# A change to a kernel

A Trainium2 kernel in Tile. Each change is traced through the code before it is run; then its result is given, and at the end why.

## The inputs

From the reference program:

~~~python
kernel_name = 'mk_adj_preln_d4_adj_512_17d222'
~~~

The reference program's inputs, by name, type and shape:

~~~text
x: float32 [128, 64, 512]
adj: float32 [128, 64, 64]
nodemask: float32 [128, 64]
L0_gnn_Wqk: float32 [512, 1024]
L0_gnn_Wv: float32 [512, 512]
L1_gnn_Wq_w: float32 [512, 512]
L1_gnn_Wq_b: float32 [512]
L1_gnn_Wk_w: float32 [512, 512]
L1_gnn_Wk_b: float32 [512]
L1_gnn_Wv_w: float32 [512, 512]
L1_gnn_Wv_b: float32 [512]
L2_gnn_Wq: float32 [512, 512]
L2_gnn_bq: float32 [512]
L2_gnn_Wk: float32 [512, 512]
L2_gnn_bk: float32 [512]
L2_gnn_Wv: float32 [512, 512]
L2_gnn_bv: float32 [512]
L2_gnn_Wo: float32 [512, 512]
L2_gnn_bo: float32 [512]
L3_gnn_Wv: float32 [512, 512]
L3_gnn_bv: float32 [512]
L3_gnn_aw: float32 [1024, 1]
L3_gnn_ab: float32 [1]
L3_gnn_Wk: float32 [3, 512, 512]
L3_gnn_bk: float32 [3, 512]
~~~

## The kernel

This version passes the check below. Parts that the changes do not touch are left out, as marked.

~~~python
from contextlib import ExitStack
import concourse.bass as bass
import concourse.tile as tile
from concourse import mybir
from concourse.masks import make_identity
from concourse._compat import with_exitstack
FP = mybir.dt.float32
AF = mybir.ActivationFunctionType
ALU = mybir.AluOpType
AX = mybir.AxisListType
P = 128
N = 64
D = 512
K = D // P
H = 8
TT = 2
T = TT * P
F = D // 2
EPS = 1e-5
@with_exitstack
def kernel_body(ctx: ExitStack, tc: tile.TileContext, a: dict, out: bass.AP):
    nc = tc.nc
    x_d, adj_d, adjT_d = a["x"], a["adj"], a["adjT"]
    n_tok = x_d.shape[0]
    n_blk = n_tok // T
    const = ctx.enter_context(tc.tile_pool(name="const", bufs=1))
    wpool = ctx.enter_context(tc.tile_pool(name="weights", bufs=1))
    big = ctx.enter_context(tc.tile_pool(name="big", bufs=2))
    med = ctx.enter_context(tc.tile_pool(name="med", bufs=3))
    snap = ctx.enter_context(tc.tile_pool(name="snap", bufs=2))
    small = ctx.enter_context(tc.tile_pool(name="small", bufs=3))
    ps_tr = ctx.enter_context(tc.tile_pool(name="ps_tr", bufs=2, space=bass.MemoryType.PSUM))
    ps_mm = ctx.enter_context(tc.tile_pool(name="ps_mm", bufs=4, space=bass.MemoryType.PSUM))
    ps_sc = ctx.enter_context(tc.tile_pool(name="ps_sc", bufs=2, space=bass.MemoryType.PSUM))
    def tokens(ap):
        return ap.rearrange("(t p) d -> p t d", p=P)
    def rows(b: int):
        return slice(b * T, (b + 1) * T)
    def load_x(b: int, source, stage: int):
        x = big.tile([P, TT, D], FP, tag="x", name=f"x{stage}_{b}", bufs=5)
        nc.sync.dma_start(x, tokens(source))
        return x
    def load_adjT(b: int, stage: int):
        adjT = med.tile([P, TT, N], FP, tag="adjT", name=f"adjT{stage}_{b}")
        nc.sync.dma_start(adjT, tokens(adjT_d[rows(b), :]))
        return adjT
    def load_adjq(b: int):
        adjq = med.tile([P, TT, 2, N], FP, tag="adjq", name=f"adjq_{b}")
        aq = adj_d[rows(b), :].rearrange("(t g q) j -> q t g j", g=2, q=N)
        for g in range(2):
            nc.sync.dma_start(adjq[g * N : (g + 1) * N], aq)
        return adjq
    B11, B21, B22, T1, T2, T4, T3 = range(7)
    quarters = ((B11, T3), (B21, B22))
    def slot(place: int, name: str):
        return wpool.tile([P, 7, 2, F], FP, tag=f"w{place}", name=name)
    sums_of_weights = ((T1, T3, B11), (T2, B22, T1), (T4, B21, T2), (T3, B22, T3))
    def formed(w, engine):
        for to, x, y in sums_of_weights:
            last = engine.tensor_tensor(w[:, to], w[:, x], w[:, y], ALU.subtract)
        return last
    chores = []
    def later(w):
        chores.extend((w, s) for s in sums_of_weights)
    def chore(n: int = 1):
        with tc.issue_after(behind[0].ins):
            for _ in range(min(n, len(chores))):
                w, (to, x, y) = chores.pop(0)
                nc.gpsimd.tensor_tensor(w[:, to], w[:, x], w[:, y], ALU.subtract)
    def fetched(name: str, place: int, queue):
        w = slot(place, name)
        for i in range(2):
            for j in range(2):
                queue.dma_start(
                    w[:, quarters[i][j]],
                    a[name][i * F : (i + 1) * F, j * F : (j + 1) * F].rearrange(
                        "(k p) o -> p k o", p=P
                    ),
                )
        return w
    def weight(name: str, place: int, queue):
        w = fetched(name, place, queue)
        formed(w, nc.gpsimd)
        return w
    def column(name: str):
        c = const.tile([P, K], FP, tag=name, name=name)
        nc.sync.dma_start(c, a[name])
        return c
    def row(name: str):
        r = const.tile([P, D], FP, tag=name, name=name)
        nc.sync.dma_start(r, a[name].to_broadcast([P, D]))
        return r
    def factor(ap, which: str, layer: int, queue):
        w = slot({"q": 4, "k": 5}[which], f"{which}_{layer}").rearrange("p s k o -> p (s k o)")
        w = [w[:, k * D : (k + 1) * D] for k in range(7)]
        for k in range(K):
            queue.dma_start(w[k], ap[k * P : (k + 1) * P, :])
        return w
    f0 = [
        factor(a["L0_Wqk"][:, i * D : (i + 1) * D], c, 0, queue)
        for i, (c, queue) in enumerate((("q", nc.scalar), ("k", nc.sync)))
    ]
    first = load_x(0, x_d[rows(0), :], 0), load_adjT(0, 0)
    mcol = const.tile([P, n_tok // P], FP, tag="mcol", name="mcol")
# ... lines 105 to 108 left out
    ident = const.tile([P, P], FP, tag="ident", name="ident")
    make_identity(nc, ident)
    ones_bd = const.tile([P, P], FP, tag="ones_bd", name="ones_bd")
    nc.gpsimd.memset(ones_bd, 0.0)
    eye = const.tile([P, N], FP, tag="eye", name="eye")
    for g in range(2):
        h = slice(g * N, (g + 1) * N)
        nc.vector.memset(ones_bd[h, h], 1.0)
        nc.vector.tensor_copy(eye[h, :], ident[h, h])
    neghalf = const.tile([P, TT], FP, tag="neghalf", name="neghalf")
    nc.gpsimd.memset(neghalf, -0.5)
    behind_norm = {}
    def norm(x, name: str):
        stats = small.tile([P, TT, 6], FP, tag="stats", name=f"stats_{name}")
        mv = small.tile([P, TT, 2], FP, tag="mv", name=f"mv_{name}")
# ... lines 124 to 126 left out
        ve = small.tile([P, TT], FP, tag="ve", name=f"ve_{name}")
        nc.vector.tensor_scalar(ve, mv[:, :, 1], EPS, None, ALU.add)
        rstd = small.tile([P, TT], FP, tag="rstd", name=f"rstd_{name}")
        by_rows = nc.gpsimd.tensor_tensor(rstd, ve, neghalf, ALU.pow)
        nmr = small.tile([P, TT], FP, tag="nmr", name=f"nmr_{name}")
# ... lines 132 to 134 left out
        behind_norm.setdefault(0, (by_rows, scaled))
        hs = []
        for t in range(TT):
            h = med.tile([P, D], FP, tag="h", name=f"h_{name}_{t}", bufs=6)
            hs.append(h)
            nc.scalar.activation(
                h, x[:, t, :], AF.Relu, bias=nmr[:, t : t + 1], scale=rstd[:, t : t + 1]
            )
        return hs
    def transposed(hs, name: str):
        hT = big.tile([P, K, T], FP, tag="hT", name=f"hT_{name}")
        for t, h in enumerate(hs):
            pt = ps_tr.tile([P, K, P], FP, tag="tr", name=f"tr_{name}_{t}")
            for k in range(K):
                nc.tensor.transpose(pt[:, k, :], h[:, k * P : (k + 1) * P], ident)
            ht = hT[:, :, t * P : (t + 1) * P]
            if t % 2:
                nc.scalar.copy(ht, pt)
            else:
                nc.vector.tensor_copy(ht, pt)
        return hT
    def norm_T(x, name: str):
        hs = norm(x, name)
        return hs, transposed(hs, name)
    kept_ab, kept_p = [None], [None]
    behind = [None]
    def sums(hT, name: str, places=("S", "S")):
        A11, A12, A21, A22 = (
            hT[:, j * 2 : (j + 1) * 2, i * P : (i + 1) * P] for i in range(2) for j in range(2)
        )
        (S1, S2), (S3, S4) = (
            (s[:, 0], s[:, 1])
            for s in (
                med.tile([P, 2, 2, P], FP, tag=tag, name=f"S{i}_{name}", bufs=6 if tag == "S" else 3)
                for i, tag in enumerate(places)
            )
        )
        nc.gpsimd.tensor_tensor(S1, A21, A22, ALU.add)
        nc.gpsimd.tensor_tensor(S2, S1, A11, ALU.subtract)
        nc.gpsimd.tensor_tensor(S4, A12, S2, ALU.subtract)
        behind[0] = nc.gpsimd.tensor_tensor(S3, A11, A21, ALU.subtract)
        return {1: (A11, B11), 4: (A22, T4), 5: (S1, T1), 6: (S2, T2),
                2: (A12, B21), 3: (S4, B22), 7: (S3, T3)}
    class Product:
        def __init__(self, name: str, feature_major: bool = False):
            self.name, self.feature_major = name, feature_major
            ab = ps_mm.tile([P, 2, F], FP, tag="mm", name=f"ab_{name}")
            dc = ps_mm.tile([P, 2, F], FP, tag="mm", name=f"dc_{name}")
            self.a, self.b, self.d, self.c = ab[:, 0], ab[:, 1], dc[:, 0], dc[:, 1]
            self.begun = set()
        def add(self, which: int, ops, w, last: bool = True):
# ... lines 186 to 190 left out
            for k in range(2):
                if self.feature_major:
                    for m in range(2):
                        nc.tensor.matmul(
                            dst[:, m * P : (m + 1) * P],
                            w[:, place, k, m * P : (m + 1) * P], left[:, k, :],
                            start=key not in self.begun, stop=last and k == 1, skip_group_check=True,
                        )
                        self.begun.add(key)
                else:
                    nc.tensor.matmul(
                        dst, left[:, k, :], w[:, place, k, :],
                        start=key not in self.begun, stop=last and k == 1, skip_group_check=True,
                    )
                    self.begun.add(key)
        def early(self, ops, w, which, last: bool = True):
            for i in which:
                self.add(i, ops, w, last)
        def temp(self, tag):
            return snap.tile([P, F], FP, tag=tag, name=f"{tag}_{self.name}")
        def first(self, ops, w, beside: bool = False):
            self.early(ops, w, (5, 1) if beside else (1, 6))
            if not beside:
                self.keep_ab()
        def second(self, ops, w, bias=None, beside: bool = False):
            self.early(ops, w, (6, 4) if beside else (5, 4))
            if beside:
                self.keep_ab()
            self.keep_dc(bias)
        def keep_ab(self):
            self.p1, self.u2 = self.temp("p1"), self.temp("u2")
            kept_p[0] = nc.scalar.copy(self.p1, self.a)
            self.kept = nc.vector.tensor_tensor(self.u2, self.b, self.p1, ALU.add)
            kept_ab[0] = self.kept
        def keep_dc(self, bias=None):
            self.p5, self.u3 = self.temp("p5"), self.temp("u3")
            if bias is None:
                nc.scalar.copy(self.p5, self.c)
            else:
                for m in range(2):
                    f = slice(m * P, (m + 1) * P)
                    nc.scalar.activation(
                        self.p5[:, f], self.c[:, f], AF.Identity, bias=bias[:, 2 + m : 3 + m]
                    )
        def late(self, ops, w, last: bool = True):
            for i in (2, 7, 3):
                self.add(i, ops, w, last)
        def store(self, y):
            nc.scalar.copy(y[:, 0, :F], self.a)
            nc.vector.tensor_tensor(self.u3, self.b, self.p1, ALU.add)
            nc.vector.tensor_tensor(y[:, 1, :F], self.d, self.u3, ALU.add)
            nc.vector.tensor_tensor(y[:, 0, F:], self.c, self.u2, ALU.add)
            nc.gpsimd.tensor_tensor(y[:, 1, F:], self.u3, self.p5, ALU.add)
# ... lines 244 to 266 left out
        def add_to(self, x):
            nc.gpsimd.tensor_tensor(x[:, 0, F:], self.u2, x[:, 0, F:], ALU.add)
            nc.gpsimd.tensor_tensor(x[:, 1, F:], self.p5, x[:, 1, F:], ALU.add)
            nc.vector.tensor_tensor(self.u3, self.b, self.p1, ALU.add)
            nc.vector.tensor_tensor(x[:, 0, :F], self.a, x[:, 0, :F], ALU.add)
            nc.vector.tensor_tensor(x[:, 1, :F], self.d, x[:, 1, :F], ALU.add)
            self.taken = nc.vector.tensor_tensor(x[:, 0, F:], self.c, x[:, 0, F:], ALU.add)
            nc.gpsimd.tensor_tensor(x[:, 1, F:], self.u3, x[:, 1, F:], ALU.add)
            behind[0] = nc.gpsimd.tensor_tensor(
                x[:, 1, :F], self.u3, x[:, 1, :F], ALU.add
            )
    def side_by_side(*parts, between=()):
        between = iter(between)
        made = []
        for ops, w, bias, store, name in parts:
            p = Product(name, bias is not None)
            p.first(ops, w, len(parts) > 1)
            if not made:
                for act in next(between, ()):
                    act()
            p.second(ops, w, bias, len(parts) > 1)
            made.append(p)
        for p, (ops, w, bias, store, name) in zip(made, parts):
            for act in next(between, ()):
                act()
            p.late(ops, w)
            store(p)
        for acts in between:
            for act in acts:
                act()
        return made
    def products(uT, vT, name: str):
        ps = ps_sc.tile([P, TT, N], FP, tag="sc", name=f"sc_{name}")
        for t in range(TT):
            for k in range(K):
                for g in range(2):
                    c = slice(t * P + g * N, t * P + (g + 1) * N)
                    nc.tensor.matmul(
                        ps[g * N : (g + 1) * N, t, :], uT[:, k, c], vT[:, k, c],
                        start=(k == 0), stop=(k == K - 1), skip_group_check=True,
                    )
        return ps
    half = [slice(g * N, (g + 1) * N) for g in range(2)]
    def neighbour_sums(ps, e, us):
        for t in range(TT):
            for g in range(2):
                nc.tensor.matmul(
                    ps[t][half[g ^ t]], e[half[g], t, :], us[t][half[g]], start=True, stop=True
                )
        return [(0, slice(0, P), slice(0, P))] + [(1, half[g], half[1 - g]) for g in range(2)]
    def graph_sums(e, cols: int, name: str):
        ps = ps_sc.tile([P, cols], FP, tag="sc", name=f"sm_{name}")
        nc.tensor.matmul(ps, ones_bd, e, start=True, stop=True)
        return ps
    def reciprocals(e, name: str):
        den = graph_sums(e.rearrange("p t i -> p (t i)"), TT * N, name)
        r = small.tile([P, TT, N], FP, tag="r", name=f"r_{name}", bufs=2)
        nc.vector.reciprocal(r.rearrange("p t i -> p (t i)"), den)
        return r
    def transpose_weights(*pairs):
        pts = [
            [
                pool.tile([P, K, P], FP, tag=tag, name=f"tw_{name}_{m}")
                for m, (pool, tag) in enumerate(places)
            ]
            for w, name, places, on_scalar, to in pairs
        ]
        for k in range(K):
            for (w, *_), mine in zip(pairs, pts):
                for m, pt in enumerate(mine):
                    nc.tensor.transpose(pt[:, k, :], w[k][:, m * P : (m + 1) * P], ident)
        last = [None, None]
        for m in range(K):
            for (_, _, _, on_scalar, to), mine in zip(pairs, pts):
                flat = mine[m].rearrange("p k i -> p (k i)")
                if m in on_scalar:
                    last[1] = nc.scalar.copy(to[m], flat)
                else:
                    last[0] = nc.vector.tensor_copy(to[m], flat)
        return last
    in_mm = ((ps_mm, "mm"),) * K
    elsewhere = ((ps_tr, "tr"), (ps_sc, "sc")) * 2
    def folded(aT, bT, layer: int, m, amid=lambda: None):
        for i in range(K):
            pm = ps_mm.tile([P, D], FP, tag="mm", name=f"pf_{layer}_{i}")
# ... lines 352 to 357 left out
            nc.vector.tensor_copy(m[:, quarters[i // 2][1], i % 2, :], pm[:, F:])
            if i == 1 - layer:
                with tc.issue_after(last.ins):
                    amid()
        return m
    def setup0():
        m = folded(*f0, 0, slot(0, "fold0"), lambda: turned(0))
        last = formed(m, nc.vector)
        msc = const.tile([P, n_tok // P], FP, tag="msc", name="msc")
        with tc.issue_after(behind_norm[0][1].ins):
            nc.vector.tensor_scalar(msc, mcol, -(float(D) ** -0.5), None, ALU.mult)
        return m, msc, last
    def setup1():
        qT, kT = (factor(a[f"L1_W{c}"], c, 1, nc.sync) for c in "qk")
        bias = big.tile([P, 2, P, K], FP, tag="v", name="b1qk")
        for i, n in enumerate(("L1_bq", "L1_bk")):
            nc.sync.dma_start(
                bias[:, i], a[n].rearrange("(o p) k -> o p k", o=1).to_broadcast([P, P, K])
            )
        w1v = fetched("L1_Wv", 3, nc.sync)
        yield
        rows = [med.tile([P, K, P], FP, tag="pT", name=f"b1_{i}", bufs=3) for i in range(2)]
        for i, r in enumerate(rows):
            nc.scalar.copy(r.rearrange("o k p -> o p k"), bias[:, i])
        rows = [r.rearrange("o k p -> o (k p)") for r in rows]
        yield
        u = const.tile([P, K], FP, tag="u1", name="u1")
        cc = small.tile([P, K], FP, tag="cc", name="c1", bufs=1)
        d = const.tile([P, 1], FP, tag="d1", name="d1")
        c1 = const.tile([P, 2, D + 1], FP, tag="u3", name="c1")[:, 0, :D]
        m = slot(2, "fold1")
        qt, kt = (
            f[K:] + [m[:, spare].rearrange("p k o -> p (k o)")]
            for f, spare in ((qT, T1), (kT, T2))
        )
        transpose_weights((qT, "q1", in_mm, range(K), qt))
        taken = transpose_weights((kT, "k1", elsewhere, (1, 3), kt))
        folded(kt, qt, 1, m, lambda: layer0_end(0, *softmax))
        formed(m, nc.gpsimd)
        with tc.issue_after(behind[0].ins):
            formed(w1v, nc.gpsimd)
        def dots(*sums):
            for to, x, by in sums:
                junk = med.tile([P, D], FP, tag="e2", name="bias1", bufs=3)
                nc.vector.scalar_tensor_tensor(
                    junk, x, 1.0, rows[by], ALU.mult, ALU.mult, accum_out=to
                )
        with tc.issue_after(taken[0].ins):
            dots((d, rows[0], 1))
            dots(*((u[:, k : k + 1], qT[k], 1) for k in range(K)))
            dots(*((cc[:, k : k + 1], kT[k], 0) for k in range(K)))
        crow = tc.dram_tile([1, D], FP, name="c1_row")
        nc.sync.dma_start(crow.rearrange("o (k p) -> p (o k)", p=P), cc)
        nc.sync.dma_start(c1, crow.to_broadcast([P, D]))
        w2 = [fetched(f"L2_W{c}", 4 + i, nc.sync) for i, c in enumerate("qk")]
        for w in w2:
            later(w)
        yield m, u, c1, d, w1v, w2
    def layer0(b: int, x, adjT, hs, hT, between, before):
        ops = sums(hT, f"0_{b}")
        gv = big.tile([P, 2, TT, D], FP, tag="qk", name=f"gv_{b}")
        am = small.tile([P, TT, N], FP, tag="am", name=f"am_{b}", bufs=2)
        with tc.issue_after(behind_norm[0][0].ins):
            nc.gpsimd.tensor_tensor(
                am,
                adjT,
                mcol[:, b * TT : (b + 1) * TT].unsqueeze(2).to_broadcast([P, TT, N]),
                ALU.mult,
            )
        before()
        pa = [
            pool.tile([P, D], FP, tag=tag, name=f"pa_{b}_{t}")
            for t, (pool, tag) in enumerate((
                ((ps_sc, "sc"), (ps_sc if b % 2 else ps_mm, "sc" if b % 2 else "mm"))
                if b else ((ps_tr, "tr"),) * 2
            ))
        ]
        aggs = [
            med.tile([P, D], FP, tag="agg", name=f"agg_{b}_{t}", bufs=2) for t in range(TT)
        ]
        for t, to, at in neighbour_sums(pa, am, hs):
            nc.scalar.copy(aggs[t][to], pa[t][at])
        parts = [
            (ops, m0, None, lambda p: p.store(gv[:, 0]), f"g0_{b}"),
            (ops, w0v, None, lambda p: p.store(gv[:, 1]), f"v0_{b}"),
        ]
        side_by_side(*parts[:: 1 if b else -1], between=between)
        w = small.tile([P, TT], FP, tag="w", name=f"w_{b}")
        for t in range(TT):
            nc.vector.scalar_tensor_tensor(
                aggs[t], gv[:, 0, t, :], msc[:, b * TT + t : b * TT + t + 1], aggs[t],
                ALU.mult, ALU.mult, accum_out=w[:, t : t + 1],
            )
        wd = small.tile([P, TT, N], FP, tag="e", name=f"wd_{b}")
        nc.vector.tensor_tensor(
            wd,
            eye.unsqueeze(1).to_broadcast([P, TT, N]),
            w.unsqueeze(2).to_broadcast([P, TT, N]),
            ALU.mult,
        )
        return x, gv, w, wd
    def layer0_end(b: int, x, gv, w, wd):
        wrow = graph_sums(wd.rearrange("p t i -> p (t i)"), TT * N, f"w_{b}")
        mn = small.tile([P, TT], FP, tag="mx0", name=f"mn0_{b}")
        nc.vector.tensor_reduce(
            mn, wrow.rearrange("p (t i) -> p t i", t=TT), AX.X, ALU.min
        )
        nc.vector.tensor_tensor(w, w, mn, ALU.subtract)
        tot = small.tile([P, TT], FP, tag="tot", name=f"tot_{b}")
        for t in range(TT):
            nc.scalar.activation(
                wd[:, t, :], wrow[:, t * N : (t + 1) * N], AF.Exp, bias=mn[:, t : t + 1],
                scale=-1.0, accum_out=tot[:, t : t + 1],
            )
        ex = small.tile([P, TT], FP, tag="ex", name=f"ex_{b}")
        nc.scalar.activation(ex, w, AF.Exp, scale=-1.0)
        att = small.tile([P, TT], FP, tag="att", name=f"att_{b}")
        nc.vector.reciprocal(att, tot)
        nc.vector.tensor_tensor(att, att, ex, ALU.mult)
        for t in range(TT):
            nc.vector.scalar_tensor_tensor(
                x[:, t, :], gv[:, 1, t, :], att[:, t : t + 1], x[:, t, :], ALU.mult, ALU.add
            )
    def layer1(b: int, x, adjT, hs, hT, between, before):
        m1, u1, c1, d1, w1v = made1[:5]
        ops = sums(hT, f"1_{b}")
        gT = big.tile([P, K, T], FP, tag="qk", name=f"gT_{b}")
        v = big.tile([P, TT, D], FP, tag="v", name=f"v1_{b}")
        _, of_v = side_by_side(
            (ops, m1, u1, lambda p: p.store_T(gT, u1), f"g1_{b}"),
            (ops, w1v, None, lambda p: p.store(v), f"v1_{b}"),
            between=between,
        )
        be = small.tile([P, TT], FP, tag="be", name=f"be_{b}")
        for t in range(TT):
            hc = med.tile([P, D], FP, tag="agg", name=f"hc_{b}_{t}", bufs=2)
            with tc.issue_after(of_v.kept.ins):
                nc.vector.scalar_tensor_tensor(
                    hc, hs[t], 1.0, c1, ALU.mult, ALU.mult, accum_out=be[:, t : t + 1]
                )
        nc.vector.tensor_scalar(be, be, d1, None, ALU.add)
        before()
        s = products(gT, hT, f"1_{b}")
        e = small.tile([P, TT, N], FP, tag="e", name=f"e1_{b}")
        for t in range(TT):
            nc.scalar.activation(e[:, t, :], s[:, t, :], AF.Exp, bias=be[:, t : t + 1])
        nc.vector.tensor_tensor(e, e, adjT, ALU.mult)
        return of_v, v, e
    def layer1_end(b: int, x, v, e, to):
        po = [ps_tr.tile([P, D], FP, tag="tr", name=f"po1_{b}_{t}") for t in range(TT)]
        pool, tag = (ps_mm, "mm") if b + 1 < n_blk else (ps_sc, "sc")
        den = [pool.tile([P, 1], FP, tag=tag, name=f"den1_{b}_{t}") for t in range(TT)]
        for t in range(TT):
            for g in range(2):
                nc.tensor.matmul(
                    den[t][half[g ^ t]], e[half[g], t, :], ones_bd[half[g], g * N : g * N + 1],
                    start=True, stop=True,
                )
        parts = neighbour_sums(po, e, [v[:, t, :] for t in range(TT)])
        r = small.tile([P, TT], FP, tag="r1", name=f"r1_{b}")
        for t in range(TT):
            nc.vector.reciprocal(r[:, t : t + 1], den[t])
        for t, out_at, at in parts:
            nc.vector.scalar_tensor_tensor(
                x[out_at, t, :], po[t][at], r[at, t : t + 1], x[out_at, t, :], ALU.mult, ALU.add
            )
        nc.sync.dma_start(tokens(to), x)
    hq = H // 2
    def setup2():
        bvc = const.tile([P, K], FP, tag="b2v", name="b2v")
        nc.sync.dma_start(bvc, a["L2_bv"].rearrange("o (k p) -> p (o k)", p=P))
        made = bvc, row("L2_bo"), fetched("L2_Wv", 0, nc.sync), fetched("L2_Wo", 1, nc.sync)
        for w in made[2:]:
            later(w)
        return made
    of_qk = {}
    def layer2_in(b: int, hT, between=()):
        with tc.issue_after((of_qk[b - 1][1].stored if b else behind[0]).ins):
            ops = sums(hT, f"2_{b}")
        qk = big.tile([P, 2, K, T], FP, tag="qk", name=f"qk_{b}")
        of_qk[b] = side_by_side(*(
            (ops, w, bias, lambda p, i=i, bias=bias: p.store_T(qk[:, i], bias), f"{'qk'[i]}2_{b}")
            for i, (w, bias) in enumerate(zip(made1[5], (b2q, b2k)))
        ), between=between)
        return qk, ops
    def values(b: int, ops):
        p = Product(f"v2_{b}")
        p.first(ops, made2[2])
        p.second(ops, made2[2])
        yield
        p.late(ops, made2[2])
        v = big.tile([P, TT, D], FP, tag="v", name=f"v2_{b}")
        p.store(v)
        yield v
    def layer2_scores(b: int, adjq, qk):
        ss = [
            ps_sc.tile([P, TT, hq // 2, 2, N], FP, tag="sc", name=f"s2_{b}_{o}") for o in range(2)
        ]
        for t in range(TT):
            for c in range(hq):
                for g in range(2):
                    tok = slice(t * P + g * N, t * P + (g + 1) * N)
                    for par in range(2):
                        f = slice(par * N, (par + 1) * N)
                        half = par ^ (c % 2)
                        nc.tensor.matmul(
                            ss[c % 2][half * N : (half + 1) * N, t, c // 2, g, :],
                            qk[f, 0, c, tok], qk[f, 1, c, tok],
                            start=True, stop=True,
                        )
        es = []
        for o in range(2):
            e = med.tile([P, TT, hq // 2, 2, N], FP, tag="e2", name=f"e2_{b}_{o}", bufs=3)
# ... lines 571 to 579 left out
            mx = small.tile([P, TT * hq], FP, tag="mx2", name=f"mx2_{b}_{o}")
# ... lines 581 to 584 left out
            nc.scalar.activation(e, e, AF.Exp, scale=0.25)
            es.append(e)
        return es
    def layer2_divided(b: int, es):
        for o, e in enumerate(es):
            eh = e.rearrange("p t c g j -> p (t c g) j")
            r = small.tile([P, TT * hq], FP, tag="r2", name=f"r2_{b}_{o}")
            nc.vector.tensor_reduce(r, eh, AX.X, ALU.add)
            nc.vector.reciprocal(r, r)
            nc.gpsimd.tensor_tensor(
                eh, eh, r.unsqueeze(2).to_broadcast([P, TT * hq, N]), ALU.mult
            )
    def layer2_turned(b: int, es):
        pTs = []
        for o, e in enumerate(es):
            pt = ps_tr.tile([P, TT, hq // 2, P], FP, tag="tr", name=f"tr2_{b}_{o}")
# ... lines 601 to 605 left out
            pT = med.tile([P, TT, hq // 2, P], FP, tag="pT", name=f"pT_{b}_{o}", bufs=3)
            nc.scalar.copy(pT, pt)
            pTs.append(pT)
        return pTs
    def layer2_context(b: int, v, pTs):
        pcs = [
            ps_tr.tile([P, hq, TT, N], FP, tag="tr", name=f"pc_{b}_{g}") for g in range(2)
# ... lines 613 to 626 left out
        cT = big.tile([P, K, T], FP, tag="hT", name=f"cT_{b}")
# ... lines 628 to 638 left out
    def out_part(b: int, x, cT):
        return sums(cT, f"c_{b}"), made2[3], None, lambda p: p.add_to(x), f"o2_{b}"
    def setup3():
        aw = const.tile([P, K, 2], FP, tag="aw", name="aw")
        nc.sync.dma_start(aw, a["L3_aw"])
        bv = const.tile([P, K], FP, tag="bv3", name="bv3")
        nc.sync.dma_start(bv, a["L3_bv"])
        ab = const.tile([P, 1], FP, tag="ab", name="ab")
        nc.sync.dma_start(ab, a["L3_ab"].to_broadcast([P, 1]))
        pair = big.tile([P, 2, D], FP, tag="v", name="w3vT")
        chunks = [pair[:, k, :] for k in range(2)] + [
            med.tile([P, D], FP, tag="agg", name=f"w3vT_{k}", bufs=2) for k in range(2, K)
        ]
        for k, w in enumerate(chunks):
            nc.sync.dma_start(w, a["L3_WvT"][k * P : (k + 1) * P, :])
        pu = ps_sc.tile([2, D], FP, tag="sc", name="pu3")
        pc = ps_sc.tile([2, 1], FP, tag="sc", name="pc3")
        for k in range(K):
            for to, x in ((pu, chunks[k]), (pc, bv[:, k : k + 1])):
                nc.tensor.matmul(to, aw[:, k, :], x, start=(k == 0), stop=(k == K - 1))
        us2 = med.tile([2, D], FP, tag="h", name="us2", bufs=6)
        cs2 = small.tile([2, 1], FP, tag="cc", name="cs2", bufs=1)
# ... lines 661 to 665 left out
        uc = const.tile([P, 2, D + 1], FP, tag="u3", name="u3")
# ... lines 667 to 670 left out
        c3 = const.tile([P, 1], FP, tag="c3", name="c3")
        nc.vector.tensor_tensor(c3, uc[:, 0, D:], uc[:, 1, D:], ALU.add)
        nc.vector.tensor_tensor(c3, c3, ab, ALU.add)
        bs = const.tile([P, D], FP, tag="bs", name="bs")
        nc.sync.dma_start(bs, a["L3_bk"][0:1, :].to_broadcast([P, D]))
        for i in range(1, 3):
            bi = med.tile([P, D], FP, tag="agg", name=f"bk{i}", bufs=2)
# ... lines 678 to 682 left out
    def fetch3(b: int):
        if b < n_blk:
            loaded3[b] = load_x(b, x2[b], 3), load_adjT(b, 3)
    def layer3_norm(b: int):
        x, adjT = loaded3.pop(b)
        return x, adjT, norm(x, f"3_{b}")
    def layer3_dots(b: int, x, adjT, hs):
        us, c3, _ = made3
        sij = small.tile([P, 2, TT], FP, tag="sij", name=f"sij_{b}")
        for s in range(2):
            for t in range(TT):
                hu = med.tile([P, D], FP, tag="agg", name=f"hu_{b}_{s}_{t}", bufs=2)
                nc.vector.scalar_tensor_tensor(
                    hu, hs[t], 1.0, us[s], ALU.mult, ALU.mult,
                    accum_out=sij[:, s, t : t + 1],
                )
        di = small.tile([P, TT, N], FP, tag="e", name=f"di_{b}")
# ... lines 700 to 705 left out
        sj = small.tile([P, TT], FP, tag="sj", name=f"sj_{b}")
        nc.vector.tensor_scalar(sj, sij[:, 0, :], c3, None, ALU.add)
        return x, adjT, hs, di, sj
    def layer3_in(b: int, x, adjT, hs, e, sj, made: list):
        pi = graph_sums(e.rearrange("p t i -> p (t i)"), TT * N, f"i_{b}")
# ... lines 711 to 718 left out
        al = small.tile([P, TT, N], FP, tag="am", name=f"al_{b}", bufs=2)
        nc.vector.tensor_tensor(al, e, adjT, ALU.mult)
        yield
        made.append((x, al, sums(transposed(hs, f"3_{b}"), f"3_{b}")))
        yield
    def layer3_head(b: int, ops, between):
        y = big.tile([P, 2, TT, D], FP, tag="qk", name=f"y12_{b}")
        side_by_side(*(
            (ops, w3[i], None, lambda p, i=i: p.store(y[:, i - 1]), f"y{i}_{b}") for i in (2, 1)
        ), between=between)
        return y
    def layer3_tail(b: int, al, ops, y):
        p = Product(f"y0_{b}")
        last = b + 1 == n_blk
        p.first(ops, w3[0])
        if not last:
            p.second(ops, w3[0])
        yield
        den = [ps_tr.tile([P, 1], FP, tag="tr", name=f"den3_{b}_{t}") for t in range(TT)]
        for t in range(TT):
            for g in range(2):
                nc.tensor.matmul(
                    den[t][half[g ^ t]], al[half[g], t, :], ones_bd[half[g], g * N : g * N + 1],
                    start=True, stop=True,
                )
        po = [ps_sc.tile([P, D], FP, tag="sc", name=f"po2_{b}_{t}") for t in range(TT)]
        parts = neighbour_sums(po, al, [y[:, 1, t, :] for t in range(TT)])
        r = small.tile([P, TT], FP, tag="r1", name=f"r3_{b}")
        for t in range(TT):
            nc.vector.tensor_scalar(r[:, t : t + 1], den[t], 1e-12, None, ALU.add)
        nc.vector.reciprocal(r, r)
        for t, to, at in parts:
            nc.vector.scalar_tensor_tensor(
                y[to, 0, t, :], po[t][at], r[at, t : t + 1], y[to, 0, t, :], ALU.mult, ALU.add
            )
        bs = made3[2]
        y0 = big.tile([P, TT, D], FP, tag="v", name=f"y0_{b}")
        if last:
            p.second(ops, w3[0])
        else:
            nc.gpsimd.tensor_tensor(p.u2, p.u2, bs[:, F:], ALU.add)
        nc.gpsimd.tensor_tensor(p.p5, p.p5, bs[:, F:], ALU.add)
# ... lines 761 to 779 left out
    def layer3_end(b: int, x, al, y, r, y0):
        po = [ps_sc.tile([P, D], FP, tag="sc", name=f"po3_{b}_{t}") for t in range(TT)]
        tz = [med.tile([P, D], FP, tag="pT", name=f"tz_{b}_{t}", bufs=3) for t in range(TT)]
        for t, out_at, at in neighbour_sums(po, al, [y[:, 0, t, :] for t in range(TT)]):
            nc.scalar.activation(tz[t][out_at], po[t][at], AF.Copy, scale=r[at, t : t + 1])
        for t in range(TT):
            nc.gpsimd.tensor_tensor(tz[t], tz[t], y0[:, t, :], ALU.add)
            nc.vector.scalar_tensor_tensor(
                x[:, t, :], tz[t], 0.0, x[:, t, :], ALU.max, ALU.add
            )
        nc.sync.dma_start(tokens(out[rows(b), :]), x)
    def layer3_last(b: int, x, al, y, r, y0, ops, p):
        po = [ps_sc.tile([P, D], FP, tag="sc", name=f"po3_{b}_{t}") for t in range(TT)]
        tz = [med.tile([P, D], FP, tag="pT", name=f"tz_{b}_{t}", bufs=3) for t in range(TT)]
        to = tokens(out[rows(b), :])
        parts = neighbour_sums(po, al, [y[:, 0, t, :] for t in range(TT)])
        p.add(2, ops, w3[0])
# ... lines 797 to 800 left out
        for t, out_at, at in parts[1:]:
# ... lines 802 to 805 left out
        for t in range(TT):
            nc.vector.scalar_tensor_tensor(
                x[:, t, :], tz[t], 0.0, x[:, t, :], ALU.max, ALU.add
            )
            nc.sync.dma_start(to[:, t], x[:, t])
    x1 = [tc.dram_tile([T, D], FP, name=f"x1_{b}") for b in range(n_blk)]
    x2 = [tc.dram_tile([T, D], FP, name=f"x2_{b}") for b in range(n_blk)]
    steps = [(layer, b0 + i) for b0 in range(0, n_blk, 2) for layer in (0, 1) for i in (0, 1)]
    loaded = {0: first}
    normed = {}
    def prepare(i: int):
        layer, b = steps[i]
        if b not in loaded:
            loaded[b] = load_x(b, x_d[rows(b), :], 0), load_adjT(b, 0)
        normed[i] = norm(loaded[b][0], f"{layer}_{b}")
    def second():
        with tc.issue_after(of_m0.ins):
            prepare(1)
    def further():
        with tc.issue_after(kept_ab[0].ins), tc.issue_after(kept_p[0].ins):
            next(setup)
    def turned(i: int):
        layer, b = steps[i]
        normed[i] = normed[i], transposed(normed[i], f"{layer}_{b}")
    loaded2, normed2 = {}, {}
    def fetch2(b: int):
        if b < n_blk:
            loaded2[b] = load_x(b, x1[b], 2), load_adjq(b)
    def prepare2(b: int):
        if b < n_blk:
            for t in range(TT):
                x = loaded2[b][0]
                nc.vector.tensor_tensor(x[:, t, :], x[:, t, :], b1v, ALU.add)
            normed2[b] = norm(x, f"2_{b}")
    def first2(b: int, of_v):
        with tc.issue_after(of_v.kept.ins):
            prepare2(b)
    def turned2(b: int):
        if b < n_blk:
            normed2[b] = transposed(normed2[b], f"2_{b}")
    taken = transpose_weights(
        (f0[0], "q0", in_mm, (2, 3), f0[0]),
        (f0[1], "k0", ((ps_sc, "sc"), (ps_tr, "tr")) * 2, (0, 1), f0[1]),
    )
    with tc.issue_after(taken[0].ins), tc.issue_after(taken[1].ins):
        prepare(0)
    m0, msc, of_m0 = setup0()
    with tc.issue_after(behind_norm[0][1].ins):
        formed(w0v, nc.vector)
    loaded[1] = load_x(1, x_d[rows(1), :], 0), load_adjT(1, 0)
    setup = setup1()
    next(setup)
    begun = []
    def nothing():
        pass
    open_end = nothing
    for i, (layer, b) in enumerate(steps):
        if i == len(steps) - 2:
            fetch2(0)
        between = [[], [chore], []]
        if i == 0:
            between[1].append(further)
        if i == 1:
            begun = []
            made1 = next(setup)
        for n, end in begun:
            between[n].append(end)
        begun = []
        if i + 1 < len(steps):
            between[0].append(lambda: prepare(i + 1) if i else second())
            between[2].append(lambda: turned(i + 1))
        else:
            fetch2(1)
            between[0].append(lambda: first2(0, of_v))
            between[2].append(lambda: turned2(0))
        if layer == 0:
            softmax = layer0(b, *loaded[b], *normed[i], between, open_end if b % 2 else nothing)
            begun = [(0, lambda b=b, softmax=softmax: layer0_end(b, *softmax))]
        else:
            of_v, *attention = layer1(
                b, *loaded[b], *normed[i], between, open_end if b % 2 else nothing
            )
            def open_end(b=b, a=attention):
                layer1_end(b, loaded[b][0], *a, x1[b])
                if b == n_blk - 2:
                    fetch2(2)
        if i == len(steps) - 3:
            made2 = setup2()
    w3, made_in = {}, []
    made3 = normed3 = None
    ending = [lambda: None]
    def layer3_step(b: int, ahead: bool = True):
        nonlocal normed3
        x, al, ops = made_in.pop(0)
        stages = layer3_in(b + 1, *normed3, made_in) if b + 1 < n_blk else iter(())
        def begin():
            nonlocal normed3
            if b + 2 < n_blk and ahead:
                with tc.issue_after(kept_ab[0].ins):
                    normed3 = layer3_norm(b + 2)
        y = layer3_head(b, ops, [
            [begin], [ending.pop()], [lambda: next(stages, None), lambda: next(stages, None)]
        ])
        yield
        tail = layer3_tail(b, al, ops, y)
        for _ in range(2):
            next(tail)
            yield
        r, y0, kept = next(tail)
        ending.append(lambda: layer3_end(b, x, al, y, r, y0))
        if b + 1 == n_blk:
            ending[0] = lambda: layer3_last(b, x, al, y, r, y0, ops, kept)
        if b + 2 < n_blk:
            with tc.issue_after(kept.ins):
                if ahead:
                    normed3 = layer3_dots(b + 2, *normed3)
                    fetch3(b + 3)
                else:
                    fetch3(b + 2)
                    normed3 = layer3_norm(b + 2)
        yield
    qk, ops = layer2_in(0, normed2[0], [
        [lambda: first2(1, of_v), chore], [open_end, chore], [lambda: turned2(1)]
    ])
    coming = values(0, ops)
    next(coming)
    es = layer2_scores(0, loaded2[0][1], qk)
    layer2_divided(0, es)
    v = next(coming)
    behind[0] = of_qk[0][1].stored
    chore(2)
    for i in (2, 1):
        w3[i] = fetched(f"L3_Wk{i}", 1 + i, nc.sync)
        later(w3[i])
    for b in range(n_blk):
        x = loaded2[b][0]
        with tc.issue_after(behind[0].ins):
            for t in range(TT):
                nc.gpsimd.tensor_tensor(x[:, t, :], x[:, t, :], made2[1], ALU.add)
        stages = iter(())
        if b == n_blk - 2:
            stages = layer3_in(0, *normed3, made_in)
        if b + 1 < n_blk:
            qk, ops = layer2_in(b + 1, normed2[b + 1], [
                [], [lambda: chore(1 if b else 2), lambda: next(stages, None)]
            ])
        else:
            parts = layer3_step(0, False)
            next(parts)
            chore(2)
        if b == n_blk - 2:
            w3[0] = fetched("L3_Wk0", 4, nc.sync)
            later(w3[0])
        pTs = layer2_turned(b, es)
        if b + 1 < n_blk:
            with tc.issue_after(of_qk[b + 1][1].taken.ins):
                prepare2(b + 2)
            fetch2(b + 3)
            coming = values(b + 1, ops)
            next(coming)
        else:
            next(parts)
        cT = layer2_context(b, v, pTs)
        part = out_part(b, x, cT)
        if b + 1 < n_blk:
            es = layer2_scores(b + 1, loaded2[b + 1][1], qk)
            v = next(coming)
            turned2(b + 2)
            next(stages, None)
        else:
            next(parts)
            next(parts)
        (of_o,) = side_by_side(part)
        if b + 1 < n_blk:
            with tc.issue_after(of_o.kept.ins):
                layer2_divided(b + 1, es)
        chore(2 if b == n_blk - 2 else 0)
        nc.sync.dma_start(tokens(x2[b]), x)
        if b == n_blk - 4:
            made3 = setup3()
        if n_blk - 3 <= b < n_blk - 1:
            fetch3(b - n_blk + 3)
            normed3 = layer3_norm(b - n_blk + 3)
            with tc.issue_after(of_o.taken.ins):
                normed3 = layer3_dots(b - n_blk + 3, *normed3)
        elif b == n_blk - 1:
            with tc.issue_after(of_o.taken.ins):
                normed3 = layer3_dots(2, *normed3)
            fetch3(3)
    for b in range(1, n_blk):
        for _ in layer3_step(b):
            pass
    ending.pop()()
def _laid_out(i):
    def column(b):
        return b.reshape(K, P).T
    x = i["x"]
    g, n, d = x.shape
    return {
        "x": x.reshape(g * n, d),
        "adj": i["adj"].reshape(g * n, n),
        "adjT": i["adj"].transpose(0, 2, 1).reshape(g * n, n),
        "nodemask": i["nodemask"],
        "maskcol": i["nodemask"].reshape(g * n // P, P).T,
# ... lines 1010 to 1034 left out
def kernel(**inputs):
# ... lines 1036 to 1042 left out
    for name, v in _laid_out({k: _np.asarray(v) for k, v in inputs.items()}).items():
        v = _np.ascontiguousarray(v)
        arrays[f"in_{name}_dram"] = v
        args[name] = nc.dram_tensor(
# ... lines 1047 to 1049 left out
    out = nc.dram_tensor("out_0_dram", (shape[0] * shape[1], shape[2]), FP, kind="ExternalOutput").ap()
# ... lines 1051 to 1055 left out
~~~

## The check

Each version is built for the chip and then run in the instruction-level simulator with its race detector on. The run must end, and the outputs must be finite and agree with the reference within bounds. A version can fail by a data race, a semaphore race, a deadlock, NaN or inf, wrong values, a read of memory that it has not written, or a refusal by the build. The simulator fills memory that was never written with NaN and refuses most reads of bytes that still belong to an earlier tile. Tile gives a tile its slot at its first write; tiles of one tag take their slots in the order in which the code first writes them, while other ready work may be reordered; a deadlock over slots is found when the kernel is built. The race detector takes semaphore waits and drains, with what follows from them, as order. Queue order serves between TensorE's matmuls and transposes, except in the row-tile case below; on another engine it does not order a compute instruction's write after an earlier compute instruction's read, whatever the distance. It also counts as data races, when nothing orders them, two engines on one PSUM bank and 32-partition quadrant, reads included; two matmuls from different row tiles of one tiling mode into one bank and quadrant; and two Pool instructions in which different Q7 cores both read or both write the same 16 partitions, the cores being counted from each operand's start partition. A wait on an engine's compute instruction covers its earlier compute instructions. Most reads of SBUF or PSUM bytes last written under another tensor's name are refused, padding included.

## Change 1, to the kernel above

~~~diff
--- before.py
+++ after.py
@@ -295,8 +295,7 @@
             for act in acts:
                 act()
         return made
-    def products(uT, vT, name: str):
-        ps = ps_sc.tile([P, TT, N], FP, tag="sc", name=f"sc_{name}")
+    def products(uT, vT, ps):
         for t in range(TT):
             for k in range(K):
                 for g in range(2):
@@ -413,9 +412,7 @@
         for w in w2:
             later(w)
         yield m, u, c1, d, w1v, w2
-    def layer0(b: int, x, adjT, hs, hT, between, before):
-        ops = sums(hT, f"0_{b}")
-        gv = big.tile([P, 2, TT, D], FP, tag="qk", name=f"gv_{b}")
+    def layer0_sums(b: int, adjT, hs, pools):
         am = small.tile([P, TT, N], FP, tag="am", name=f"am_{b}", bufs=2)
         with tc.issue_after(behind_norm[0][0].ins):
             nc.gpsimd.tensor_tensor(
@@ -424,19 +421,23 @@
                 mcol[:, b * TT : (b + 1) * TT].unsqueeze(2).to_broadcast([P, TT, N]),
                 ALU.mult,
             )
-        before()
+        tags = {ps_tr: "tr", ps_mm: "mm", ps_sc: "sc"}
         pa = [
-            pool.tile([P, D], FP, tag=tag, name=f"pa_{b}_{t}")
-            for t, (pool, tag) in enumerate((
-                ((ps_sc, "sc"), (ps_sc if b % 2 else ps_mm, "sc" if b % 2 else "mm"))
-                if b else ((ps_tr, "tr"),) * 2
-            ))
+            pool.tile([P, D], FP, tag=tags[pool], name=f"pa_{b}_{t}")
+            for t, pool in enumerate(pools)
         ]
+        tag, bufs = ("pT", 3) if b % 2 else ("agg", 2)
         aggs = [
-            med.tile([P, D], FP, tag="agg", name=f"agg_{b}_{t}", bufs=2) for t in range(TT)
+            med.tile([P, D], FP, tag=tag, name=f"agg_{b}_{t}", bufs=bufs) for t in range(TT)
         ]
         for t, to, at in neighbour_sums(pa, am, hs):
             nc.scalar.copy(aggs[t][to], pa[t][at])
+        return aggs
+    def layer0(b: int, x, adjT, hs, hT, aggs, between):
+        ops = sums(hT, f"0_{b}")
+        gv = big.tile([P, 2, TT, D], FP, tag="qk", name=f"gv_{b}")
+        if aggs is None:
+            aggs = layer0_sums(b, adjT, hs, (ps_sc if b else ps_tr,) * 2)
         parts = [
             (ops, m0, None, lambda p: p.store(gv[:, 0]), f"g0_{b}"),
             (ops, w0v, None, lambda p: p.store(gv[:, 1]), f"v0_{b}"),
@@ -496,27 +497,29 @@
                     hc, hs[t], 1.0, c1, ALU.mult, ALU.mult, accum_out=be[:, t : t + 1]
                 )
         nc.vector.tensor_scalar(be, be, d1, None, ALU.add)
-        before()
-        s = products(gT, hT, f"1_{b}")
+        ps = ps_sc.tile([P, TT * N + TT], FP, tag="sc", name=f"sc_{b}")
+        for act in before:
+            act(ps[:, TT * N :])
+        s = products(gT, hT, ps[:, : TT * N].rearrange("p (t n) -> p t n", t=TT))
         e = small.tile([P, TT, N], FP, tag="e", name=f"e1_{b}")
         for t in range(TT):
             nc.scalar.activation(e[:, t, :], s[:, t, :], AF.Exp, bias=be[:, t : t + 1])
         nc.vector.tensor_tensor(e, e, adjT, ALU.mult)
         return of_v, v, e
-    def layer1_end(b: int, x, v, e, to):
+    def layer1_end(b: int, x, v, e, to, den=None):
+        if den is None:
+            den = ps_sc.tile([P, TT], FP, tag="sc", name=f"den1_{b}")
         po = [ps_tr.tile([P, D], FP, tag="tr", name=f"po1_{b}_{t}") for t in range(TT)]
-        pool, tag = (ps_mm, "mm") if b + 1 < n_blk else (ps_sc, "sc")
-        den = [pool.tile([P, 1], FP, tag=tag, name=f"den1_{b}_{t}") for t in range(TT)]
         for t in range(TT):
             for g in range(2):
                 nc.tensor.matmul(
-                    den[t][half[g ^ t]], e[half[g], t, :], ones_bd[half[g], g * N : g * N + 1],
+                    den[half[g ^ t], t : t + 1], e[half[g], t, :], ones_bd[half[g], g * N : g * N + 1],
                     start=True, stop=True,
                 )
         parts = neighbour_sums(po, e, [v[:, t, :] for t in range(TT)])
         r = small.tile([P, TT], FP, tag="r1", name=f"r1_{b}")
         for t in range(TT):
-            nc.vector.reciprocal(r[:, t : t + 1], den[t])
+            nc.vector.reciprocal(r[:, t : t + 1], den[:, t : t + 1])
         for t, out_at, at in parts:
             nc.vector.scalar_tensor_tensor(
                 x[out_at, t, :], po[t][at], r[at, t : t + 1], x[out_at, t, :], ALU.mult, ALU.add
@@ -856,9 +859,9 @@
     setup = setup1()
     next(setup)
     begun = []
-    def nothing():
-        pass
-    open_end = nothing
+    ends, aggs = {}, {}
+    def summed(b: int, hs, pools):
+        aggs[b] = layer0_sums(b, loaded[b][1], hs, pools)
     for i, (layer, b) in enumerate(steps):
         if i == len(steps) - 2:
             fetch2(0)
@@ -872,23 +875,31 @@
             between[n].append(end)
         begun = []
         if i + 1 < len(steps):
-            between[0].append(lambda: prepare(i + 1) if i else second())
+            if i + 1 not in normed:
+                between[0].append(lambda: prepare(i + 1) if i else second())
+            if layer and b % 2:
+                between[1].append(lambda: prepare(i + 2))
             between[2].append(lambda: turned(i + 1))
         else:
             fetch2(1)
             between[0].append(lambda: first2(0, of_v))
             between[2].append(lambda: turned2(0))
         if layer == 0:
-            softmax = layer0(b, *loaded[b], *normed[i], between, open_end if b % 2 else nothing)
+            softmax = layer0(b, *loaded[b], *normed[i], aggs.pop(b, None), between)
             begun = [(0, lambda b=b, softmax=softmax: layer0_end(b, *softmax))]
         else:
-            of_v, *attention = layer1(
-                b, *loaded[b], *normed[i], between, open_end if b % 2 else nothing
-            )
-            def open_end(b=b, a=attention):
-                layer1_end(b, loaded[b][0], *a, x1[b])
+            before = []
+            if b % 2 and i + 2 < len(steps):
+                before.append(lambda _: summed(b + 1, normed[i + 1][0], (ps_sc, ps_mm)))
+                before.append(lambda _: summed(b + 2, normed[i + 2], (ps_mm, ps_mm)))
+            if b:
+                before.append(ends.pop(b - 1))
+            of_v, *attention = layer1(b, *loaded[b], *normed[i], between, before)
+            def ended(den=None, b=b, a=attention):
+                layer1_end(b, loaded[b][0], *a, x1[b], den)
                 if b == n_blk - 2:
                     fetch2(2)
+            ends[b] = ended
         if i == len(steps) - 3:
             made2 = setup2()
     w3, made_in = {}, []
@@ -925,7 +936,7 @@
                     normed3 = layer3_norm(b + 2)
         yield
     qk, ops = layer2_in(0, normed2[0], [
-        [lambda: first2(1, of_v), chore], [open_end, chore], [lambda: turned2(1)]
+        [lambda: first2(1, of_v), chore], [ends[n_blk - 1], chore], [lambda: turned2(1)]
     ])
     coming = values(0, ops)
     next(coming)
~~~

### Trace

1. The hunks in order.
- `products`: takes its PSUM view from the caller, no `sc_{name}` tile of its own.
- `layer0_sums`: split out of `layer0`; `am` (tag "am", 2 slots), `pa` from given pools, via a dict keyed by pool objects.
- `aggs`: tag "pT" (3 slots) for odd b, "agg" (2 slots) for even b; `layer0` calls `layer0_sums` only when `aggs is None`.
- `layer1`: one tile `ps`, [P, 130] fp32, tag "sc"; columns 0–127 are the scores, columns 128–129 go to the `before` acts.
- `layer1_end`: `den` becomes one [P, TT] PSUM view in place of two [P, 1] tiles; matmuls and reciprocals index column t.
- Main loop: `ends`, `aggs`, `summed`; `prepare(i + 2)` at odd layer-1 steps; `layer1_end(b-1)` runs inside every `layer1(b)`, b ≥ 1.
- `layer2_in(0)`: `ends[n_blk - 1]` with `den=None`.

Partly left out, among others: `add`, `norm`, `store_T`, `kernel`; nothing below rests on them.

2. Which PE tiles do the denominator matmuls use? `half = [0:64, 64:128]`. The line is `nc.tensor.matmul(den[half[g ^ t], t : t + 1], e[half[g], t, :], ones_bd[half[g], g * N : g * N + 1], start=True, stop=True)`. The Trainium skill, "TensorE: Matmul & The Clock Gate", takes the row position from where the SBUF operands start and the column position from where the PSUM output starts. All four have K = 64, M = 64, so one tiling mode.
- t=0, g=0: row 0, output partitions 0–63, column 0.
- t=0, g=1: row 64, output partitions 64–127, column 0.
- t=1, g=0: row 0, output partitions 64–127, column 1.
- t=1, g=1: row 64, output partitions 0–63, column 1.

3. What did the old layout separate? `den = [pool.tile([P, 1], ...) for t in range(TT)]` gave each t its own PSUM tile and so its own bank. Inside bank t, row 0 and row 64 wrote opposite partition halves, so no quadrant saw both row tiles. Now both columns sit in one tile: 130 × 4 = 520 bytes, within one 2 KiB bank (8 bytes in the `den is None` case). Quadrants 2–3 of that bank get (t=0, g=1) from row 64 and, as the very next matmul, (t=1, g=0) from row 0. Quadrants 0–1 get (0,0) from row 0 and (1,1) from row 64.

4. Is anything ordering (0,1) before (1,0)? They write different columns of one tile, and Tile gives two TensorE instructions queue order only. Both read `e` and `ones_bd`, which are ready before the first of the four; a wait on VectorE's `e` says nothing about completion of an earlier one of these four matmuls. No `issue_after`, drain or reader lies between them: the reciprocals come after `neighbour_sums`. What remains is TensorE queue order, and the check excludes that across row tiles. The Trainium skill, "PSUM — Partial Sum Buffer", states that different row tiles may not access one bank at once, that software has to synchronise them, and that such a pair raises the collision error or gives wrong sums. The pair is a race by the check's own definition, present on every call of `layer1_end`.

5. When is it first reached? Steps: i=0 (0,0), 1 (0,1), 2 (1,0), 3 (1,1), 4 (0,2), and so on. At i=2, b=0, `before` is empty. At i=3, b=1, `before` ends with `ends.pop(0)`, which calls `layer1_end(0, ..., den=ps[:, 128:])`. First occurrence is step 3; middle steps repeat it, and the last call in `layer2_in(0)` repeats it in `den1_{b}`.

6. Scores in the same bank. `products` writes `ps[g*N:(g+1)*N, t, :]` from `uT[:, k, c]` on all 128 partitions, K = 128: another tiling mode, so queue order serves against the den matmuls. Their `start=(k == 0)` clears written-bits, not data; each den is a single `start=True, stop=True` matmul, so its value survives. The t=1 group starts after the t=0 group has ended on those quadrants. VectorE's `reciprocal` of den against TensorE's score writes and ScalarE's `Exp` reads is a two-engine pair inside one tile, which Tile serialises per bank. Values close; only step 4 stays open.

7. Does slot pressure deadlock the build first? Tag "sc", 2 slots, at step 3: `ps` is declared first but gets its slot at first write. Write order: `pa_2_0` (sc), then the den matmul into `ps`. `pa_2_0` is released by `nc.scalar.copy(aggs[t][to], pa[t][at])`, which needs an "agg" slot. `hc_1_0`, `hc_1_1` hold both and are released on completion of their own `scalar_tensor_tensor`, which needs no PSUM. Free.
Tag "mm", 4 slots: `pa_2_1`, `pa_3_0`, `pa_3_1` follow the four product tiles of step 3, which are released by `store_T` and `store`, written earlier. No cycle.

8. Tags "agg" and "pT" across steps. `agg_2_*` are held from step 3 to the `scalar_tensor_tensor` at the end of `layer0(2)`, step 4; the next "agg" write is `hc_2_0` at step 6. `agg_3_*` take two "pT" slots until step 5. Earlier "pT" tiles: `b1_0`, `b1_1` (written at step 0 via `further`), then `agg_1_0`, `agg_1_1` at step 1. That is four tiles for three slots. `b1_0` is last read by `dots(... kT[k], 0)` in `next(setup)`, which runs before `layer0(1)` in program order and does not depend on `agg_1_1`. The fourth tile waits and then proceeds. Sizes: [P, K, P] and [P, D] are both 2 KiB per partition, so no growth.

9. Tag "h", 6 slots, at step 3: `h_1_1` (2, read by `hc`), `h_0_2` (2, `prepare(4)`), `h_0_3` (2, `prepare(5)`): exactly 6. `h_1_0` was released at step 2. `h_0_2` and `h_0_3` are read by `summed` at step 3; `h_0_3` is last read by `turned(5)` at step 4. At step 4 `5 in normed`, so no new norm. Fits.

10. Tag "x", 5 slots, and "adjT", 3 slots. At step 3 x0, x1, x2, x3 are live: 4. `adjT_3` is the fourth adjT tile and needs `adjT_0`'s slot, whose last reader is `tensor_tensor(e, e, adjT)` at step 2. `adjT_1` lasts to the end of step 3, `adjT_2` to step 6. At step 7 `adjT_4` takes `adjT_1`'s slot and `adjT_5` takes `adjT_2`'s, both released. No wait on a later instruction.

11. Python-level use. `normed[i + 1][0]` is `hs` after `turned(i + 1)` ran in `between[2]`; `normed[i + 2]` is still the bare list. `prepare(i + 2)` sits under `i + 1 < len(steps)` with b odd, where i + 2 is a valid layer-0 step. `fetch2(2)` runs inside the last step, after `layer1_end(n_blk - 2)`, reading `x1[2]`, stored by then; x tiles live are two layer-1 blocks and `x2_0..2`, five, with one freed by that store. The `tags` dict needs pool objects as keys, which the printed lines do not decide.

12. Weighing. Slot counts in steps 7–10 close, tightly for "h" and "pT", so a build deadlock is possible but not shown. The row-tile pair of step 4 is certain on every schedule: adjacent matmuls from rows 64 and 0, one 64×64 mode, one bank, quadrants 2–3, with only queue order between them. The forecast is a data race, a PSUM bank conflict in the den matmuls of `layer1_end(0)` at step 3.

Verdict before the run: it fails with a data race (chance of passing: 6 in 100).

### Result

The version failed with a data race.

~~~text
PsumBankConflict: PSUM bank conflict (core 0): PE WRITE(sc_1_983) and the earlier PE WRITE(sc_1_983) both use PSUM bank 7, partitions 64-95, and nothing orders them: the earlier instruction is PE instruction #312 and engine PE is only synchronized with PE instructions through #300. PSUM collision: two Tensor Engine matmuls from different row tiles (stationary operands at SBUF partitions 64 and 0, tiling mode 64x64) write the same PSUM bank quadrant (partitions 64-127 and 64-127) without ordering. The PE array runs different row tiles of one tiling mode concurrently; on trn2 this is NRT error 1004 (PSUM_COLLISION) at 4 or more fp32 columns per matmul and silently wrong sums at 1-2 columns.
Prior Instruction I-1013 :  PE Matmult out=[dt.float32@sc_1_983_set+8448:[[130, 64], [1, 1]]] in=[dt.float32@ones_bd_114_set+8256:[[128, 64], [1, 1]], dt.float32@e1_0_837_set+8192:[[128, 64], [1, 64]]] start_tensor_calc=True stop_tensor_calc=True tile_size=(64, 64) tile_position=(64, 64) 
Current Instruction I-1014 :  PE Matmult out=[dt.float32@sc_1_983_set+8449:[[130, 64], [1, 1]]] in=[dt.float32@ones_bd_114_set:[[128, 64], [1, 1]], dt.float32@e1_0_837_set+64:[[128, 64], [1, 64]]] start_tensor_calc=True stop_tensor_calc=True tile_size=(64, 64) tile_position=(0, 64) 
~~~

## Trying a fix

Step 4 of the trace found this fault. I-1013, row tile 64, writes `den[half[1], 0:1]`; I-1014, row tile 0, writes `den[half[1], 1:2]`. Both are in `sc_1_983`, bank 7, partitions 64-127. A repair must keep each row tile on its own partition half of the shared bank.

~~~diff
--- before.py
+++ after.py
@@ -514,11 +514,11 @@
             for g in range(2):
                 nc.tensor.matmul(
-                    den[half[g ^ t], t : t + 1], e[half[g], t, :], ones_bd[half[g], g * N : g * N + 1],
+                    den[half[g], t : t + 1], e[half[g], t, :], ones_bd[half[g], g * N : g * N + 1],
                     start=True, stop=True,
                 )
         parts = neighbour_sums(po, e, [v[:, t, :] for t in range(TT)])
         r = small.tile([P, TT], FP, tag="r1", name=f"r1_{b}")
-        for t in range(TT):
-            nc.vector.reciprocal(r[:, t : t + 1], den[:, t : t + 1])
+        for t, out_at, at in parts:
+            nc.vector.reciprocal(r[at, t : t + 1], den[out_at, t : t + 1])
         for t, out_at, at in parts:
             nc.vector.scalar_tensor_tensor(
~~~

Row tile 0 now writes only partitions 0-63 and row tile 64 only 64-127, for both columns, so no quadrant sees two row tiles. For t=1 the reciprocals move each graph's sums to the half that `r[at, ...]` reads, beside `po[t][at]`. The new risk is a reciprocal whose output starts on another half than its input, and one more VectorE instruction. Slots are unchanged. A later fault may still have been hidden by this one. Chance of passing: 85 in 100.

The patched version passed the check.

The run confirms that one row tile per partition half ends the race at every `layer1_end` call that it made, with right values; it was not on a chip. The patch cures the fault and keeps one shared tile for denominators and scores. It adds no wait; it gives up the swapped halves and spends one more `reciprocal` per call. The "must" in the text before the patch is too strict: one PSUM tile per t, as before the change, or a wait between the two row tiles' writes would also keep the rule. The mirror pair on partitions 0–63 went with it. The halves of the patch were not tested apart.

## Why change 1 failed

The check's rule decides: TensorE queue order does not serve across row tiles of one tiling mode that write one bank and quadrant, and disjoint columns do not help. Before the change the same matmuls, with the same swapped halves, were protected by one PSUM tile per t: a bank held one t only, so its two row tiles stayed on opposite partition halves.

The Trainium skill, "PSUM — Partial Sum Buffer", and the message agree that such writes give silently wrong sums at 1–2 columns per matmul; these write one column, so a chip would likely return wrong denominators (not run).

The trace in hindsight. Step 4 decided it: "What remains is TensorE queue order, and the check excludes that across row tiles". Steps 2, 3 and 5 gave the pair, the partitions and the tile, and they hold; the tile and `e` named in the message are those of the call from step i=3. The close of step 1, "nothing below rests on them", is false of the left-out parts: step 7 rests on `store_T`.

The failing version was built and began to run, which settles the doubts on slot deadlock (steps 7–10) and on the `tags` dict keyed by pools (step 11). The patched version passed with both denominator columns still beside the scores in `ps`, which supports step 6 in the simulator only. The trace named no second fault, and the run of the patched version showed none.

To carry over. When separate PSUM tiles are merged into columns of one tile, list each matmul's operand start partition and output quadrants. Two row tiles of one tiling mode must not write the same bank and quadrant without a wait or a drain that orders them, even on disjoint columns.
